# A change to a kernel

A Trainium2 kernel in raw Bass. Each change is traced through the code before it is run; then its result is given, and at the end why.

## The inputs

From the reference program:

~~~python
kernel_name = 'mk_macaron_d1_jaxref_r4_acb5e0'
_drawn_inputs = setup_inputs
def setup_inputs(seed: int=0):
    np.random.seed(seed)
    _w = jnp.asarray
    def _L0_attn_setup():
        import jax, jax.numpy as jnp
        import numpy as np
        B, S, D, H = (2, 512, 256, 16)
        DK = D // H
        NEG = -65504.0
        key = jax.random.key(seed)
        ks = jax.random.split(key, 5)
        scale = 1.0 / np.sqrt(D)
        return {'x': jax.random.normal(ks[0], (B, S, D), dtype=jnp.float32), 'W_q': jax.random.normal(ks[1], (D, D), dtype=jnp.float32) * scale, 'W_k': jax.random.normal(ks[2], (D, D), dtype=jnp.float32) * scale, 'W_v': jax.random.normal(ks[3], (D, D), dtype=jnp.float32) * scale, 'W_o': jax.random.normal(ks[4], (D, D), dtype=jnp.float32) * scale}
    _L0_attn_in = _L0_attn_setup()
    def _L0_ffn_setup():
        import jax, jax.numpy as jnp
        import numpy as np
        B, S, D = (4, 1024, 256)
        H = 1024
        RH = 256
        E = 16
        K = 2
        NS = 1
        def _swiglu(x, w1, w2, w3):
            return jax.nn.silu(x @ w1) * (x @ w2) @ w3
        key = jax.random.key(seed)
        ks = jax.random.split(key, 9)
        s = 0.02
        return {'x': jax.random.normal(ks[0], (B, S, D), dtype=jnp.float32), 'router_w': jax.random.normal(ks[1], (D, E), dtype=jnp.float32) * s, 'expert_bias': jnp.zeros((E,), dtype=jnp.float32), 'shared_w1': jax.random.normal(ks[2], (NS, D, H), dtype=jnp.float32) * s, 'shared_w2': jax.random.normal(ks[3], (NS, D, H), dtype=jnp.float32) * s, 'shared_w3': jax.random.normal(ks[4], (NS, H, D), dtype=jnp.float32) * s, 'routed_w1': jax.random.normal(ks[5], (E, D, RH), dtype=jnp.float32) * s, 'routed_w2': jax.random.normal(ks[6], (E, D, RH), dtype=jnp.float32) * s, 'routed_w3': jax.random.normal(ks[7], (E, RH, D), dtype=jnp.float32) * s}
    _L0_ffn_in = _L0_ffn_setup()
    _d = {'L0_attn_x': _L0_attn_in['x'], 'L0_attn_W_q': _L0_attn_in['W_q'], 'L0_attn_W_k': _L0_attn_in['W_k'], 'L0_attn_W_v': _L0_attn_in['W_v'], 'L0_attn_W_o': _L0_attn_in['W_o'], 'L0_ffn_router_w': _L0_ffn_in['router_w'], 'L0_ffn_expert_bias': _L0_ffn_in['expert_bias'], 'L0_ffn_shared_w1': _L0_ffn_in['shared_w1'], 'L0_ffn_shared_w2': _L0_ffn_in['shared_w2'], 'L0_ffn_shared_w3': _L0_ffn_in['shared_w3'], 'L0_ffn_routed_w1': _L0_ffn_in['routed_w1'], 'L0_ffn_routed_w2': _L0_ffn_in['routed_w2'], 'L0_ffn_routed_w3': _L0_ffn_in['routed_w3']}
    _x0 = _d['L0_attn_x']
    _d['L0_attn_x'] = jax.random.normal(jax.random.fold_in(jax.random.key(seed), 1), (8, 512, 256), dtype=_x0.dtype)
    del _x0
    return _d
def setup_inputs(seed=0):
    import zlib
    import numpy as np
    out = dict(_drawn_inputs(seed))
    spreads = {'L0_ffn_expert_bias': (0.0, 0.54)}
    factors = {'L0_ffn_router_w': 5.86,
     'L0_ffn_routed_w1': 4.339,
     'L0_ffn_routed_w2': 4.295,
     'L0_ffn_routed_w3': 4.292}
    for name, (base, spread) in spreads.items():
        noise = np.random.default_rng([zlib.crc32(name.encode()), seed]).standard_normal(out[name].shape)
        drawn = base * np.exp(spread * noise) if base else spread * noise
        out[name] = jnp.asarray(drawn.astype(out[name].dtype))
    for name, factor in factors.items():
        out[name] = (out[name] * factor).astype(out[name].dtype)
    return out
~~~

## The kernel

This version passes the check below. Parts that the changes do not touch are left out, as marked.

~~~python
import math
from contextlib import ExitStack
import concourse.bass as bass
from concourse import mybir
P = 128
F32 = mybir.dt.float32
F32R = mybir.dt.float32r
BF16 = mybir.dt.bfloat16
I32 = mybir.dt.int32
U32 = mybir.dt.uint32
ALU = mybir.AluOpType
ACT = mybir.ActivationFunctionType
AX = mybir.AxisListType
CT = 4
CHUNK = CT * P
# ... lines 16 to 21 left out
        self.B, self.S, self.D = x.shape
        self.T = self.B * self.S
        self.NT = self.T // P
        self.NC = self.T // CHUNK
        self.KD = self.D // P
# ... lines 27 to 30 left out
        self.JS = self.SH // P
# ... lines 32 to 36 left out
class Mem:
# ... lines 38 to 43 left out
    def over(self, name, shape, dt=F32):
        with self.nc.sbuf_tensor(self.tag + name, shape, dt) as at:
            return at
    def sem(self, name):
        return self.nc.alloc_semaphore(self.tag + name)
    def sems(self, name, n):
        return [self.sem(f"{name}{i}") for i in range(n)]
def norm_first(nc, z, g, dram, pre, x_src):
    with ExitStack() as ctx:
        m = Mem(nc, ctx, "nf_")
        used = [0]
        def part(shape):
# ... lines 56 to 62 left out
        xnT = part([2, z.KD, CHUNK])
# ... lines 64 to 93 left out
        a_lo = m.sem("a_lo")
        a_out = m.sem("a_out")
        KD, E = z.KD, z.E
        att = pre.att
        PIECES = pieces(z, raw12, raw3, pre)
        block = ctx.enter_context(nc.Block())
        @block.sync
        def _(sp):
# ... lines 102 to 105 left out
            def store(c, c2, u, more):
# ... lines 107 to 116 left out
                sp.dma_start(dram.xnT[:, :, bass.ds(c * CHUNK, CHUNK)], xnT[:, u]).then_inc(xn_out[u], 16)
# ... lines 118 to 131 left out
            for i, w in enumerate((dram.W_q, dram.W_k, dram.W_v)):
                sp.dma_start(att.wraw[:, :, i], w.rearrange("(k p) n -> p k n", p=P)).then_inc(a_in, 16)
# ... lines 134 to 138 left out
            sp.wait_ge(a_lo, 8 * KD + 1)
            sp.sem_inc(g.held, 1)
            sp.dma_start(dram.wqk, att.wqk[:].bitcast(F32).rearrange("p h k g n -> p (h k g n)")).then_inc(a_out, 16)
            sp.dma_start(dram.wv, att.wv[:].bitcast(F32).rearrange("p h k n -> p (h k n)")).then_inc(a_out, 16)
            for u in range(2):
                sp.wait_ge(xn_out[u], 32 * (z.NC // 2))
# ... lines 145 to 147 left out
        def _(dve):
            def tile(c, t):
                return x[:, bass.ds(c * (CT * z.D) + t * z.D, z.D)]
            def moments(c, c2, u):
# ... lines 152 to 155 left out
                dve.sem_inc(g.held, 1)
# ... lines 157 to 176 left out
            def low_weights(j):
                k, half = j // 2, j % 2
                dve.wait_ge(a_hi, 2 * j + 2)
                for i in range(2):
                    nc.vector.tensor_tensor(columns(att, 1, k, i, half), given(att, k, i, half),
                                            columns(att, 0, k, i, half), ALU.subtract).then_inc(a_lo, 2)
# ... lines 183 to 190 left out
            nc.vector.tensor_tensor(att.wv[:, 1], att.wraw[:, :, 2], att.wv[:, 0], ALU.subtract).then_inc(a_lo, 1)
# ... lines 192 to 195 left out
        def _(pool):
# ... lines 197 to 206 left out
            def low_piece(i):
                raw, parts = PIECES[i]
                pool.wait_ge(w_hi, i + 1)
                nc.gpsimd.tensor_tensor(parts[:, 1], raw, parts[:, 0], ALU.subtract).then_inc(w_lo, 1)
# ... lines 211 to 228 left out
            nc.gpsimd.tensor_tensor(pre.xparts[:, 1, 1], xnT[:, 0], pre.xparts[:, 1, 0], ALU.subtract).then_inc(x_lo, 1)
# ... lines 230 to 275 left out
        def _(act):
            def chunk(c, c2, u, first):
# ... lines 278 to 281 left out
                nc.scalar.copy(xnT[:, u], psT[:, u]).then_inc(xnT_in, 1)
            def high_piece(i):
                raw, parts = PIECES[i]
                act.wait_ge(w_in[i], 16)
                nc.scalar.copy(parts[:, 0], raw).then_inc(w_hi, 1)
            chunk(0, 0, 0, True)
            act.wait_ge(xnT_in, 1)
            nc.scalar.copy(pre.xparts[:, 1, 0], xnT[:, 0]).then_inc(x_hi, 1)
# ... lines 290 to 292 left out
            for c in range(2, z.NC):
# ... lines 294 to 296 left out
                if c == 2:
                    act.wait_ge(a_in, 48)
                    nc.scalar.mul(att.wraw[:, :, 0], att.wraw[:, :, 0], QSCALE).then_inc(a_scaled, 1)
                    act.wait_ge(a_scaled, 1)
                elif c < 7:
                    k, half = (c - 3) // 2, (c - 3) % 2
                    for i in range(2):
                        nc.scalar.copy(columns(att, 0, k, i, half), given(att, k, i, half)).then_inc(a_hi, 1)
                    if c == 6:
                        nc.scalar.copy(att.wv[:, 0], att.wraw[:, :, 2]).then_inc(a_hi, 1)
# ... lines 307 to 312 left out
def piece_source(z, dram, i):
    if i < 4:
        h, w = i // 2, i % 2
        src = (dram.shared_w1, dram.shared_w2)[w].rearrange("(k p) n -> p k n", p=P)
# ... lines 317 to 319 left out
HEADS, HEAD = 16, 16
GROUP = 4
GROUPS = HEADS // GROUP
GROUP_ROWS = GROUP * HEAD
KEEP = 4
QSCALE = float(HEAD) ** -0.5
def attention_memory(z, m):
    a = Names()
    n = z.E * (z.KD * 2 * z.RH + z.KR * z.D)
    a.ew = m.over("ew", [P, n])
    a.whi = m.over("whi", [P, n], F32R)
    a.kT = m.sb("kT", [P, KEEP, GROUP, CHUNK], F32R)
# ... lines 332 to 338 stand in the diff
    a.stat = m.sb("stat", [P, 2, CT, 6])
    a.mv = m.sb("mv", [P, 2, CT, 2])
    a.veps = m.sb("veps", [P, 2, CT])
    a.rstd = m.sb("rstd", [P, 2, CT])
    used = 12288 + 4096 + 2048 + 1024 + z.KD * 3 * z.D + z.KD * 2 * 2 * GROUPS * GROUP_ROWS + 2 * z.KD * z.D + 80
    m.sb("rest", [P, n - used])
    return a
def second_memory(z, m):
# ... lines 347 to 349 left out
    own.xq = m.over("xq", [P, 4, CT // 2, z.D])
# ... lines 351 to 362 left out
def attention_rows(z, m):
# ... lines 364 to 385 left out
    r.pick = m.sb("pick", [2, 2, CHUNK])
    r.identb = m.sb("identb", [P, P], BF16)
    r.maskq = m.sb("maskq", [P, GROUP, P], BF16)
# ... lines 389 to 391 left out
    used = 4096 + 1024 + 2 * 128 + 512 + 1024 + 512 + 3 * 1024 + 80 + 5 * 1024 + 64 + 256 + 2 * 256 + 15 * CHUNK
    m.sb("rest", [P, n - used])
    return r
# ... lines 395 to 400 stand in the diff
def given(a, k, i, half):
    return a.wraw[:, k, i, :].rearrange("p (g j a d) -> p g a d j", g=GROUPS, j=2, a=2)[:, :, half]
def shared_parts(z, m):
# ... lines 404 to 406 left out
    pre.sw3 = m.sb("sw3", [P, 2, z.JS, z.D], F32R)
    pre.hparts = m.sb("hparts", [P, 2, 2, CHUNK], F32R)
    pre.xq = m.over("xq", [P, 4, CT // 2, z.D])
    pre.xq_w = m.over("xq_w", [P, EW])
    pre.xq_lo = m.over("xq_lo", [P, EW], F32R)
# ... lines 412 to 418 left out
def feed_forward(nc, z, g, dram, tag, x_src, pre, post, out):
    KD, KR, E, NT, RH = z.KD, z.KR, z.E, z.NT, z.RH
    TE = NT * E
    NB, NC = z.NB, z.NC
    BEHIND = NC - 3 if pre is None else NC - 2
# ... lines 424 to 429 left out
    exact = not fill
    with ExitStack() as ctx:
# ... lines 432 to 435 left out
        else:
            att = pre.att
# ... lines 438 to 482 left out
        AN = 5 if exact else 4
# ... lines 484 to 489 left out
        psR, psC = bank[6], bank[7]
# ... lines 491 to 499 left out
        else:
            raw_in = m.sems("raw_in", 7)
            hi_made = m.sem("hi_made")
            lo_made = m.sem("lo_made")
            lo_st = m.sems("lo_st", 7)
            hi_st = m.sem("hi_st")
            a_w_in = m.sem("a_w_in")
            a_x_in = m.sems("a_x_in", 2)
            y_scaled = m.sem("y_scaled")
            a_st = m.sem("a_st")
            a_var = m.sem("a_var")
            a_dev = m.sem("a_dev")
# ... lines 512 to 517 stand in the diff
        xr_ld = m.sems("xr_ld", 2)
        sh_st = m.sems("sh_st", 2)
        scored = m.sem("scored")
        rt = m.sem("rt")
        picked = m.sem("picked")
# ... lines 523 to 535 left out
        xb_ld = m.sems("xb_ld", NC - BEHIND)
        xq_ld = m.sems("xq_ld", 4)
        scat = m.sems("scat", 4)
        all_scat = m.sem("all_scat")
        xs_ld = m.sems("xs_ld", 4)
# ... lines 541 to 547 left out
        y_st = m.sems("y_st", 4)
        acc_ld = m.sems("acc_ld", AN)
        y_ld = m.sems("y_ld", GS)
# ... lines 551 to 559 left out
        lo_ld = m.sems("lo_ld", RING)
        lo_ready = m.sem("lo_ready")
        summed = m.sem("summed")
        acc_st = m.sems("acc_st", AN)
# ... lines 564 to 567 left out
        def steps(eng, body, unrolled=False):
# ... lines 569 to 572 left out
            if not unrolled:
                with eng.Fori(0, (E - 2) // 2) as turn:
                    for part in range(2):
                        for r in range(4):
                            body(turn * 2 + (part + 2), r, lambda lag: True, part)
# ... lines 578 to 584 left out
            return PLACE[:e].count(PLACE[e])
        def place(e):
            if PLACE[e] == 6:
# ... lines 588 to 594 stand in the diff
            for c in range(BEHIND):
                body(c, c // 2, U(c), c == 0, False)
        def chunks_behind(eng, body):
            for c in range(BEHIND, NC):
                body(c, c // 2, U(c), c == BEHIND, c == NC - 1)
        @block.sync
        def _(sp):
            def load_x(c):
                sp.dma_start(rawx[:], dram.xnT[:, :, bass.ds(c * CHUNK, CHUNK)]).then_inc(rawx_ld, 16)
# ... lines 604 to 606 left out
            def store(c, u):
                sp.wait_ge(sh_done, c * 4 + 8)
                sp.sem_inc(g.held, 1)
                sp.dma_start(dram.sh[bass.ds(c * CHUNK, CHUNK), :].rearrange("(t p) d -> p t d", p=P), xr[:, u]
                             ).then_inc(sh_st[u], 16)
            if exact:
                sp.wait_ge(tail.o_ev, tail.TG)
# ... lines 614 to 624 left out
            def load_expert(e):
                if used_before(e):
                    sp.wait_ge(lo_st[PLACE[e]], 16 * used_before(e))
                to, _ = place(e)
                w12 = to[:, 0:W12].rearrange("p (k n) -> p k n", k=KD)
                w3 = to[:, W12:].rearrange("p (k n) -> p k n", k=KR)
                for dst, src in ((w12[:, :, 0:RH], dram.routed_w1), (w12[:, :, RH:], dram.routed_w2),
                                 (w3, dram.routed_w3)):
                    sp.dma_start(dst, src[e].rearrange("(k p) n -> p k n", p=P)).then_inc(raw_in[PLACE[e]], 16)
            def store_low(e):
                sp.wait_ge(lo_made, 2 * e + 2)
                sp.sem_inc(g.held, 1)
                _, lo = place(e)
                sp.dma_start(dram.wparts[e * P:(e + 1) * P, EW:], lo.bitcast(F32)).then_inc(lo_st[PLACE[e]], 16)
# ... lines 639 to 648 left out
            def fetch(q, r):
                sp.wait_ge(tx_done, q * 4 + r + 1)
                sp.sem_inc(g.held, 1)
# ... lines 652 to 658 left out
            if exact:
# ... lines 660 to 665 left out
                sp.dma_start(tail.rec[:], dram.rec[1].rearrange("h (o n) -> h o n", o=1)
                             .to_broadcast([HEADS // KD, HEAD, CHUNK])).then_inc(tail.rec_in, 16)
# ... lines 668 to 670 left out
                sp.wait_ge(tail.o_ld[1], 16 * tail.TAKEN * (tail.TG // 2))
# ... lines 672 to 681 left out
                sp.dma_start(dram.xnT[:, :, bass.ds(C * CHUNK, CHUNK)], tail.xnT2[:]).then_inc(tail.xnT2_st, 16)
# ... lines 683 to 685 left out
                sp.wait_ge(tail.x2_st, 16 * NC)
                sp.wait_ge(tail.xn2_st, 16 * NC)
                sp.wait_ge(tail.xnT2_st, 16 * NC)
# ... lines 689 to 772 left out
            sp.wait_ge(h_lo, BEHIND * z.JS - 1)
# ... lines 774 to 776 left out
            sp.wait_ge(b_done, BEHIND * z.JS)
# ... lines 778 to 785 left out
            sp.wait_ge(h_lo, BEHIND * z.JS)
# ... lines 787 to 807 left out
            def load_acc(c):
                sp.dma_start(acc[:, c % AN], dram.sh[bass.ds(c * CHUNK, CHUNK), :].rearrange("(t p) d -> p t d", p=P)
                             ).then_inc(acc_ld[c % AN], 16)
            def store_out(c, src, sem):
# ... lines 812 to 822 left out
            if BEHIND + 2 < NC:
                sp.wait_ge(x_lo, BEHIND + 2)
                load_x(BEHIND + 2)
            load_y(3)
            if not exact:
                sp.dma_start(att.wqk[:].bitcast(F32).rearrange("p h k g n -> p (h k g n)"), dram.wqk).then_inc(a_w_in, 16)
# ... lines 829 to 834 stand in the diff
                        load_y(c + GS)
                    if c + AN < BEHIND:
                        sp.wait_ge(acc_st[c % AN], 16)
                        load_acc(c + AN)
                        if not exact:
                            sp.dma_start(att.x1[:, 1 - c], out[bass.ds(c * CHUNK, CHUNK), :]
                                         .rearrange("(t p) d -> p t d", p=P)).then_inc(a_x_in[c], 16)
                else:
                    sp.wait_ge(sh_done, c * CT + CT + 4)
                    store_out(c, xb[:, c - BEHIND], out_st if exact else g.last_st)
            for u in range(AN):
                sp.wait_ge(acc_st[u], 16 * (1 + (u + AN < BEHIND)))
            if exact:
                sp.wait_ge(out_st, 16 * (NC - BEHIND))
            else:
                sp.wait_ge(a_x_in[1], 16)
                sp.wait_ge(a_w_in, 32)
        @block.gpsimd
        def _(pool):
# ... lines 854 to 858 left out
            def send(h):
                pool.wait_ge(xq_ld[h % 4], 16 * (h // 4 + 1))
                pool.sem_inc(g.held, 1)
# ... lines 862 to 877 left out
            if fill:
# ... lines 879 to 883 left out
                pool.sem_inc(g.held, 1)
            pool.wait_ge(placed, 1)
            pool.sem_inc(g.held, 1)
            for h in range(NH):
                send(h)
                if h >= 1 and h + 3 < NH:
                    pool.wait_ge(scat[(h - 1) % 4], per * ((h - 1) // 4 + 1))
                    if exact and h + 3 == NH - 2:
                        pool.wait_ge(tail.xn2_st, 16 * NC)
# ... lines 893 to 897 left out
            for i in range(NB):
                pool.wait_ge(y_done, i + 3)
                pool.sem_inc(g.held, 1)
# ... lines 901 to 906 left out
            if not exact:
                pool.wait_ge(a_var, 1)
                nc.gpsimd.tensor_tensor(att.veps[:, 0, :], att.mv[:, 0, :, 1], g.eps[:, 0:CT], ALU.add).then_inc(a_dev, 1)
                pool.wait_ge(a_dev, 1)
                nc.gpsimd.tensor_tensor(att.rstd[:, 0, :], att.veps[:, 0, :], g.mhalf[:, 0:CT], ALU.pow).then_inc(a_dev, 1)
                pool.wait_ge(a_dev, 2)
                nc.gpsimd.tensor_tensor(att.veps[:, 0, :], att.mv[:, 0, :, 0], att.rstd[:, 0, :], ALU.mult
# ... lines 914 to 919 stand in the diff
                act.wait_ge(rawx_ld, c * 16)
                nc.scalar.copy(xparts[:, u, 0], rawx[:]).then_inc(x_hi, 1)
            def scores():
                nc.scalar.activation(score.rearrange("p t e -> p (t e)"), g.logits[:], ACT.Sigmoid).then_inc(scored, 1)
            if not exact:
                scores()
            act.sem_inc(x_hi, 1)
            def end(n):
                if n == 5:
                    for k in range(KD):
                        act.wait_ge(t2_full, k + 1)
                        nc.scalar.copy(tail.xnT2[:, k, :], (psR, psC)[k][:]).then_inc(t2_free, 1)
            def ahead(s):
                for c in range(NC):
                    if s == SCALE_AT[c]:
                        act.wait_ge(y_ld[c % GS], 16 * (c // GS + 1))
                        for t in range(CT):
# ... lines 937 to 952 stand in the diff
                        act.wait_ge(weighed, 1)
                    if e >= 10:
# ... lines 955 to 958 left out
                nc.scalar.copy(whi[:, e * EW + half * EP:e * EW + (half + 1) * EP], raw[:, half * EP:(half + 1) * EP]
                               ).then_inc(hi_made, 1)
            def chunk(c, c2, u, fresh, last):
                for j in range(z.JS):
                    n = c * z.JS + j
# ... lines 964 to 971 left out
                    nc.scalar.copy(hparts[:, j % 2, 0], hid[:, j % 2]).then_inc(h_hi, 1)
# ... lines 973 to 981 left out
            def step(q, r, has, u):
# ... lines 983 to 991 left out
                if has(1):
                    act.wait_ge(th_done, i)
                    nc.scalar.copy(hrP[:, (r - 1) % 2, 0], rTh[:, 0:KR * P]).then_inc(hT_hi, 1)
            def high_x(i, s):
                act.wait_ge(tx_done, i + 5)
                act.wait_ge(rup_done, i + 1)
                nc.scalar.copy(xsP[:, s, 0], rTx[:, 0:KD * P]).then_inc(xT_hi, 1)
# ... lines 999 to 1002 left out
        def _(dve):
# ... lines 1004 to 1013 left out
            def low_x(u, c):
                dve.wait_ge(x_hi, c + 1)
                v.tensor_tensor(xparts[:, u, 1], rawx[:], xparts[:, u, 0], ALU.subtract).then_inc(x_lo, 1)
# ... lines 1017 to 1030 left out
            def second():
                first_of(1, one2)
                link(v.tensor_tensor(both[:], one1, one2, ALU.add))
                dve.sem_inc(picked, 1)
# ... lines 1035 to 1083 left out
            def homes():
                dve.wait_ge(inv_done, NT * TOPK // QN)
                taken, part, row = (psR[:, i * NB:(i + 1) * NB] for i in range(3))
# ... lines 1087 to 1103 left out
            def residual(c):
# ... lines 1105 to 1107 left out
                else:
                    dve.wait_ge(xb_ld[c - BEHIND], 16)
                    if c == NC - 1:
                        dve.wait_ge(summed, NC)
# ... lines 1112 to 1117 left out
            def end(n):
                C = tail.C
                if n == 0:
                    for u in range(2):
                        dve.wait_ge(tail.o_ld[u], 16 * tail.TAKEN * (tail.TG // 2))
                    dve.wait_ge(tail.rec_out, 16 * 2 * C)
                    v.reciprocal(tail.turned[:, 1, :], tail.sums[:, 1, :]).then_inc(tail.rc, 1)
                elif n == 4:
                    dve.wait_ge(tail.xr_ld, 16 * NC)
                    for u in range(2):
                        dve.wait_ge(out_full, u + 1)
                        rows = tail.xres[:, 2 * u:2 * u + 2, :].rearrange("p t d -> p (t d)")
                        v.tensor_tensor(rows, rows, (psR, psC)[u][:], ALU.add).then_inc(res_done, 1)
                    dve.wait_ge(res_done, 2)
                    dve.sem_inc(g.held, 1)
# ... lines 1133 to 1135 left out
                    dve.sem_inc(g.held, 1)
# ... lines 1137 to 1139 left out
                elif n == 7:
                    dve.wait_ge(routed, 1)
                    v.tensor_copy(g.logits[:, C * (CT * E):(C + 1) * (CT * E)], psR[:, 0:CT * E]).then_inc(logit_in, 1)
# ... lines 1143 to 1190 left out
            def chunk(c, c2, u, fresh, last):
                for j in range(z.JS):
# ... lines 1193 to 1219 left out
                    v.tensor_tensor(hparts[:, j % 2, 1], hid[:, j % 2], hparts[:, j % 2, 0], ALU.subtract
                                    ).then_inc(h_lo, 1)
                    for half in range(NC * TOPK):
                        if COMBINE_AT[half] == n - BEHIND * z.JS:
                            combine(half // TOPK, half % TOPK)
                    if not exact and n >= BEHIND * z.JS:
                        ahead(n - BEHIND * z.JS)
            if exact:
                COMBINE_AT = [first + k for first in (3, 6, 8, 11, 14, 16, 19, 22) for k in range(TOPK)]
# ... lines 1229 to 1235 stand in the diff
                    dve.wait_ge(a_st, CT)
                    dve.sem_inc(g.held, 1)
# ... lines 1238 to 1247 stand in the diff
                dve.wait_ge(hi_made, 2 * e + half + 1)
                v.tensor_tensor(lo[:, own], raw[:, own], whi[:, e * EW + half * EP:e * EW + (half + 1) * EP],
                                ALU.subtract).then_inc(lo_made, 1)
            def combine(c, k):
                base = acc[:, c % AN] if c < BEHIND else xb[:, c - BEHIND]
                if k == 0:
                    if c < BEHIND:
                        dve.wait_ge(acc_ld[c % AN], 16)
                    else:
                        dve.wait_ge(xb_ld[c - BEHIND], 16)
                        if c < NC - 1:
                            dve.wait_ge(sh_done, c * CT + CT + 4)
                    dve.wait_ge(y_ld[c % GS], 16 * (c // GS + 1))
                else:
                    dve.wait_ge(mid, c * CT + CT)
                if k == 1 and not exact:
                    dve.wait_ge(y_scaled, c + 1)
                    v.tensor_tensor(base, base, yg[:, c % GS, :, 1, :], ALU.add).then_inc(summed, 1)
# ... lines 1266 to 1272 left out
                if k == 1:
                    ins.then_inc(summed, 1)
# ... lines 1275 to 1296 left out
            def low_rows(i, s):
                dve.wait_ge(xT_hi, i + 1)
                v.tensor_tensor(xsP[:, s, 1], rTx[:, 0:KD * P], xsP[:, s, 0], ALU.subtract).then_inc(xT_lo, 1)
# ... lines 1300 to 1305 left out
        def _(pe):
            pe.sem_inc(tx_done, 4)
            pe.sem_inc(rup_done, 2)
            def rank():
                pe.wait_ge(picked, 1)
                marks = both[:].rearrange("p t e -> p (t e)")
                pe.matmul(psR[:, 0:TE], g.before[:, :], marks, start=True, stop=True)
                pe.matmul(psC[:, 0:TE], g.ones[:, :], marks, start=True, stop=True).then_inc(ranked, 1)
            def pack():
                pe.wait_ge(blocked, 1)
                pe.matmul(psC[0:1, 0:WORDS], bexp[:, 1:2], g.pack[:, 0:WORDS], start=True, stop=True).then_inc(packed, 1)
# ... lines 1317 to 1374 left out
            def chunk(c, c2, u, fresh, last):
                pe.wait_ge(x_lo, c + 1)
                for j in range(z.JS):
                    up(c, u, j, fresh)
                    if exact:
                        end(c * z.JS + j)
                    if c * z.JS + j == R0 + 5:
                        rank()
                    if c * z.JS + j == (R0 + 10 if exact else 11):
                        pack()
# ... lines 1385 to 1391 stand in the diff
                                ins = pe.transpose((psR, psC)[k][:, t * P:(t + 1) * P],
                                                   att.xn[:, t, k * P:(k + 1) * P], g.ident[:, :])
                            ins.then_inc(a_turned, 1)
# ... lines 1395 to 1398 left out
                    elif not fresh:
                        down(c - 1, z.JS - 1, False)
                    word = c * z.JS + j - (BEHIND - 2) * z.JS
# ... lines 1402 to 1460 left out
            pe.wait_ge(h_done, BEHIND * z.JS + 1)
# ... lines 1462 to 1472 left out
            down(NC - 1, z.JS - 1, False)
def residents(nc, z, ctx):
    m = Mem(nc, ctx)
    g = Names()
# ... lines 1477 to 1482 stand in the diff
    g.ident = m.sb("ident", [P, P])
    g.before = m.sb("before", [P, P], BF16)
# ... lines 1485 to 1499 left out
def scratch(nc, z):
    d = Names()
    d.xn = nc.dram_tensor("xn_rows", [z.T, z.D], F32).ap()
    d.xnT = nc.dram_tensor("xn_turned", [P, z.KD, z.T], F32).ap()
    d.x1 = nc.dram_tensor("x1_rows", [z.T, z.D], F32).ap()
    d.x2 = nc.dram_tensor("x2_rows", [z.T, z.D], F32).ap()
    d.rec = nc.dram_tensor("one_over_sums", [2, 8, CHUNK], F32).ap()
    d.wqk = nc.dram_tensor("queries_and_keys_in_parts", [P, 2 * z.KD * GROUPS * 2 * GROUP_ROWS], F32).ap()
    d.wv = nc.dram_tensor("values_in_parts", [P, 2 * z.KD * z.D], F32).ap()
# ... lines 1509 to 1513 left out
def attention(nc, z, g, dram, att, mine, own):
    KD, E, D = z.KD, z.E, z.D
    H, DK, HG, NG, HD = HEADS, HEAD, GROUP, GROUPS, GROUP_ROWS
    MASK = -1.0e30
    NB_ = z.B
    TG = NB_ * NG
    UN = len(UNITS1)
    LAG = 6
# ... lines 1522 to 1528 stand in the diff
    TURNS, TURNS2 = (3, 7), (1, 6)
    ROUNDS = range(-4, TG + 2)
    ASK = {(TG - 3, 4): (0, 1), (TG - 2, 4): (2, 3), (TG - 1, 4): (4, 5)}
    SPLIT = {(TG, 5): (0, 1), (TG, 6): (2, 3), (TG, 7): (4, 5)}
    def ours(i, lo, n):
        return i if lo <= i < n else None
# ... lines 1535 to 1541 stand in the diff
        return (c, t) if s == at and c is not None else None
    def turn_of(i, s):
        c = ours(i // NG + 1, 0, NB_)
        return (c, TURNS.index(s)) if i % NG == 0 and s in TURNS and c is not None and c > 0 else None
    def out_of(i, s):
        c = ours(i // NG - 1, 0, NB_)
        return (c, AT_OUT.index(s)) if i % NG == 2 and s in AT_OUT and c is not None else None
    def turn2_of(i, s):
        c = ours(i // NG - 2, 0, NB_)
# ... lines 1551 to 1565 left out
    with ExitStack() as ctx:
        m = Mem(nc, ctx, "at_")
        wqk, wv, x1, xn, xnT, qT, kT = att.wqk, att.wv, att.x1, att.xn, att.xnT, att.qT, att.kT
        stat, mv, veps, rstd = mine.stat, mine.mv, mine.veps, mine.rstd
        wo, identb, maskq, pick, hiT, loT = mine.wo, mine.identb, mine.maskq, mine.pick, mine.hiT, mine.loT
# ... lines 1571 to 1573 left out
        PIECES = pieces(z, own.raw12[:, 1], own.raw3[:, 1], own)
# ... lines 1575 to 1581 left out
        cleared = m.sem("cleared")
        mx_clear = m.sem("mx_clear")
        va_ones = m.sem("va_ones")
        picked = m.sem("picked")
        ones_in = m.sem("ones_in")
        x1_ld = m.sems("x1_ld", 2)
# ... lines 1588 to 1590 left out
        rs1 = m.sem("rs1")
        normed1 = m.sem("normed1")
        x_hi = m.sem("x_hi")
# ... lines 1594 to 1600 stand in the diff
        s2_done = m.sem("s2_done")
        ex_done = m.sem("ex_done")
        cut_done = m.sem("cut_done")
        pv_done = m.sem("pv_done")
        o_ev = m.sem("o_ev")
        o_ld = m.sems("o_ld", 2)
# ... lines 1607 to 1618 left out
        sw_in = m.sems("sw_in", 3)
# ... lines 1620 to 1623 left out
        tail.C, tail.TG, tail.TAKEN, tail.HD, tail.HG = NB_ - 1, TG, TAKEN, HD, HG
# ... lines 1625 to 1642 left out
        def _(sp):
# ... lines 1644 to 1647 left out
            def lay_out(G):
                u, s = G % 2, G % KEEP
                hi, lo = hiT[:, u, :].bitcast(F32), loT[:, u, :].bitcast(F32)
                q, k = qT[:, s].bitcast(F32), kT[:, s].bitcast(F32)
                def put(dst, src):
                    sp.dma_start(dst, src).then_inc(laid[s], 16)
                def part(qp, kp, r):
                    if qp is not None:
                        put(q[32 * r:32 * r + 32, :, :], qp[0:HD, :])
                    if kp is not None:
                        for a in range(2):
                            to = 32 * r + DK * a
                            put(k[to:to + DK, a:HG:2, :], kp[HD + 32 * a:HD + 32 * a + 32, :])
                if G >= KEEP:
                    sp.wait_ge(s2_done, (G - KEEP + 1) * UN)
                else:
                    sp.wait_ge(cleared, G + 1)
                sp.wait_ge(hi_done, G + 1)
# ... lines 1666 to 1677 left out
            def take_out(G):
# ... lines 1679 to 1682 left out
                at, to = (gr % 2) * HD, (gr % 2) * HG * 8
                sp.dma_start(av[at:at + HD, gr // 2, :], oT[0:P:2, G % 2, :]).then_inc(o_ld[G % 2], 16)
                sp.dma_start(sums[to:to + HG * 8, gr // 2, :], oT[1:P:2 * DK, G % 2, :]).then_inc(o_ld[G % 2], 16)
# ... lines 1686 to 1690 left out
            def fetch(c, k):
                sp.wait_ge(rec_out, 16 * (2 * c + k + 1))
                if 2 * c + k > 0:
                    sp.wait_ge(scaled, 2 * c + k)
                sp.dma_start(rec[:],
                             dram.rec[k].rearrange("h (o n) -> h o n", o=1).to_broadcast([H // KD, DK, CHUNK])
# ... lines 1697 to 1702 stand in the diff
            sp.dma_start(kT[ROWS:LAST_ROWS].bitcast(F32).rearrange("p s (g a) n -> p (s g) (a n)", a=2),
                         pick[:].rearrange("p (o a) n -> p o (a n)", o=1).to_broadcast([2, KEEP * HG // 2, 2 * CHUNK])
                         ).then_inc(ones_in, 16)
            for i in ROUNDS:
                c, gr = i // NG, i % NG
                for s in range(UN):
# ... lines 1709 to 1723 left out
                    if (i, s) in ASK:
# ... lines 1725 to 1728 left out
                        if (i, s) == (TG - 3, 4):
                            sp.dma_start(raw0[:], dram.xnT[:, :, 0:CHUNK]).then_inc(x0_in, 16)
                    if gr == 1 and s == 10 and 0 <= c - 2 < NB_:
                        for k in range(KD):
                            sp.wait_ge(*gone("turn2", (c - 2, k)))
                        sp.dma_start(dram.xnT[:, :, bass.ds((c - 2) * CHUNK, CHUNK)], xnT2[:]).then_inc(xnT2_st, 16)
# ... lines 1735 to 1750 left out
        def _(pool):
            p = nc.gpsimd
            def cut(G, n):
# ... lines 1754 to 1757 left out
                pool.sem_inc(g.held, 1)
# ... lines 1759 to 1766 left out
            def normalize(i, t, dst, src):
                return p.tensor_scalar(dst[:, t, :], src[:, t, :], mv[:, i, t, 0:1], rstd[:, i, t:t + 1],
                                       ALU.subtract, ALU.mult)
            def normalize1(c, t):
                if t == 0:
# ... lines 1772 to 1777 stand in the diff
            def normalize2(c, t):
                if t == 0:
                    pool.wait_ge(rs2, c + 1)
# ... lines 1781 to 1785 left out
                    ins.then_inc(normed2, 1)
            n = [0]
            def done(ins):
# ... lines 1789 to 1797 stand in the diff
            done(p.memset(identb[:], 0.0))
            done(p.affine_select(out=identb[:], in_=identb[:], compare_op=ALU.not_equal, fill=1.0,
                                 base=0, pattern=[[-1, P]], channel_multiplier=1))
            done(p.memset(maskq[:], 0.0))
# ... lines 1802 to 1809 stand in the diff
                for s in range(UN):
                    u = i * UN + s - LAG
                    if 0 <= u < TG * UN:
# ... lines 1813 to 1822 left out
        def _(act):
# ... lines 1824 to 1832 left out
            def high(G):
                act.wait_ge(*full("proj", G))
                if G >= 2:
                    act.wait_ge(laid[(G - 2) % KEEP], 16 * LAID * ((G - 2) // KEEP + 1))
                s_.copy(hiT[:, G % 2, :], bank("proj", G)[:]).then_inc(hi_done, 1)
                if G < AHEAD:
                    hi, lo = hiT[:, G % 2, :].bitcast(F32), loT[:, G % 2, :].bitcast(F32)
                    q, k = qT[:, G].bitcast(F32), kT[:, G].bitcast(F32)
                    act.wait_ge(hi_done, G + 1)
                    act.wait_ge(cleared, G + 1)
                    s_.dma_start(q[32:64, :, :], hi[0:HD, :]).then_inc(laid[G], 16)
                    for a in range(2):
                        to = 64 + DK * a
                        s_.dma_start(k[to:to + DK, a:HG:2, :], hi[HD + 32 * a:HD + 32 * a + 32, :]).then_inc(laid[G], 16)
                    act.wait_ge(*gone("proj", G))
                    s_.dma_start(q[64:96, :, :], lo[0:HD, :]).then_inc(laid[G], 16)
# ... lines 1849 to 1855 left out
            def high_x(c, k):
# ... lines 1857 to 1859 left out
                s_.copy(xnT[:, 1 - c % 2, 0, k, :], bank("turn", (c, k))[:]).then_inc(x_hi, 1)
            def copy_o(G):
# ... lines 1862 to 1864 left out
                s_.copy(oT[:, G % 2, :], psO[:]).then_inc(o_ev, 1)
            def turned2(c, k):
# ... lines 1867 to 1870 left out
                s_.copy(xnT2[:, k, :], bank("turn2", (c, k))[:]).then_inc(sem, 1)
            def high_weights(piece):
                raw, parts = PIECES[piece]
# ... lines 1874 to 1879 stand in the diff
                    if 0 <= u < TG * UN:
                        exponentials(u // UN, u % UN)
                    if proj_of(i, s) is not None:
# ... lines 1883 to 1885 left out
                    if s == AT_WEIGH and 0 <= i - 1 < TG:
# ... lines 1887 to 1893 left out
                    if (i, s) == (TG, 9):
                        act.wait_ge(x0_in, 16)
                        act.wait_ge(s2_done, TG * UN)
                        s_.copy(own.xparts[:, 0, 0], raw0[:]).then_inc(x0_hi, 1)
        @block.vector
        def _(dve):
            v = nc.vector
            def moments(i, src, part, count, var):
                for t in range(part * CT // 2, (part + 1) * CT // 2):
                    v.bn_stats(stat[:, i, t, :], src[:, t, :]).then_inc(st, 1)
# ... lines 1904 to 1906 left out
                dve.sem_inc(g.held, 1)
# ... lines 1908 to 1926 left out
            def low(G):
                dve.wait_ge(hi_done, G + 1)
                sem, _ = gone("proj", G)
                v.tensor_tensor(loT[:, G % 2, :], bank("proj", G)[:], hiT[:, G % 2, :], ALU.subtract).then_inc(sem, 1)
# ... lines 1931 to 1968 left out
            for i in ROUNDS:
                c, gr = i // NG, i % NG
                for s in range(UN):
# ... lines 1972 to 1991 left out
                    for piece in SPLIT.get((i, s), ()):
                        raw, parts = PIECES[piece]
# ... lines 1994 to 2000 left out
        def _(pe):
# ... lines 2002 to 2006 left out
            def score1(G, n):
# ... lines 2008 to 2013 left out
                if n == 0:
                    pe.wait_ge(laid[G % KEEP], 16 * LAID * (G // KEEP + 1))
# ... lines 2016 to 2041 left out
            def turn_max(G):
# ... lines 2043 to 2046 left out
                pe.transpose(bank("max", G)[:, 0:P], mx[:, G % 2, :], g.ident[:, :]).then_inc(sem, 1)
# ... lines 2048 to 2146 left out
def macaron_kernel(nc, x, W_q, W_k, W_v, W_o, router_w, expert_bias, shared_w1, shared_w2, shared_w3,
# ... lines 2148 to 2156 left out
    with ExitStack() as ctx:
# ... lines 2158 to 2161 left out
        with ExitStack() as both:
            att = attention_memory(z, Mem(nc, both, "fa_"))
# ... lines 2164 to 2191 left out
~~~

## The check

Each version is built for the chip and then run in the instruction-level simulator with its race detector on. The run must end, and the outputs must be finite and agree with the reference within bounds. A version can fail by a data race, a semaphore race, a deadlock, NaN or inf, wrong values, a read of memory that it has not written, or a refusal by the build. The simulator fills memory that was never written with NaN and refuses most reads of bytes that still belong to an earlier tile.

## Change 1, to the kernel above

~~~diff
--- before.py
+++ after.py
@@ -332,7 +332,9 @@
     a.qT = m.sb("qT", [P, KEEP, GROUP // 2, CHUNK], F32R)
     a.xnT = m.sb("xnT", [P, 2, 2, z.KD, CHUNK], F32R)
     a.x1 = m.sb("x1", [P, 2, CT, z.D])
+    a.p1 = m.over("p1", [P, 2, CHUNK], F32R)
     a.xn = m.sb("xn", [P, CT, z.D])
+    a.p0 = m.over("p0", [P, 2, CHUNK], F32R)
     a.wraw = m.sb("wraw", [P, z.KD, 3, z.D])
     a.wqk = m.sb("wqk", [P, 2, z.KD, GROUPS, 2 * GROUP_ROWS], F32R)
     a.wv = m.sb("wv", [P, 2, z.KD, z.D], F32R)
@@ -395,6 +397,28 @@
 FREE = 16016
 UNITS1 = [(0, 0, 4), (1, 0, 2), (1, 2, 2)] + [(t, h, 1) for t in (2, 3) for h in range(GROUP)]
 UNITS2 = [(t, h, 1) for t in (0, 1) for h in range(GROUP)] + [(2, 0, 2), (2, 2, 2), (3, 0, 4)]
+ROWS = 3 * 2 * HEAD
+def lay_keys(eng, sem, att, s, parts, part, r):
+    src, k = parts[:, part, :].bitcast(F32), att.kT[:, s].bitcast(F32)
+    for a in range(2):
+        to = 32 * r + HEAD * a
+        lo = GROUP_ROWS + 32 * a
+        eng.dma_start(k[to:to + HEAD, a:GROUP:2, :], src[lo:lo + 32, :]).then_inc(sem, 16)
+def lay_queries(eng, sem, att, s, parts, part, r):
+    q = att.qT[:, s].bitcast(F32)
+    eng.dma_start(q[32 * r:32 * r + 32, :, :], parts[:, part, :].bitcast(F32)[0:GROUP_ROWS, :]).then_inc(sem, 16)
+def lay_half(eng, sem, att, s, parts, part):
+    if part == 0:
+        lay_queries(eng, sem, att, s, parts, 0, 0)
+        lay_keys(eng, sem, att, s, parts, 0, 0)
+    else:
+        lay_keys(eng, sem, att, s, parts, 1, 1)
+def lay_other(eng, sem, att, s, parts, part):
+    if part == 0:
+        lay_queries(eng, sem, att, s, parts, 0, 1)
+        lay_keys(eng, sem, att, s, parts, 0, 2)
+    else:
+        lay_queries(eng, sem, att, s, parts, 1, 2)
 def columns(a, part, k, i, half):
     lo = GROUP_ROWS * i + 32 * half
     return a.wqk[:, part, k, :, lo:lo + 32].rearrange("p g (d j) -> p g d j", j=2)
@@ -512,6 +536,11 @@
             a_normed = m.sem("a_normed")
             a_turned = m.sem("a_turned")
             a_hi = m.sem("a_hi")
+            a_lo = m.sem("a_lo")
+            a_clear = m.sem("a_clear")
+            p_full = m.sem("p_full")
+            p_hi = m.sem("p_hi")
+            p_lo = m.sem("p_lo")
         rawx_ld = m.sem("rawx_ld")
         x_hi = m.sem("x_hi")
         x_lo = m.sem("x_lo")
@@ -588,7 +617,7 @@
                 return own.xq_w[:], own.xq_lo[:]
             at = (10 + PLACE[e]) * EW
             return ewf[:, at:at + EW], whi[:, at:at + EW]
-        SCALE_AT = [2, 4, 5, 7, 8, 9, 10, 12]
+        SCALE_AT = [2, 4, 5, 7, 8, 9, 11, 13]
         def U(c):
             return (c + BEHIND + 1) % 2
         def chunks_before(eng, body):
@@ -829,6 +858,13 @@
                 sp.dma_start(att.wv[:].bitcast(F32).rearrange("p h k n -> p (h k n)"), dram.wv).then_inc(a_w_in, 16)
             for c in range(NC):
                 sp.wait_ge(summed, c + 1)
+                if not exact and c == NC - 1:
+                    sp.wait_ge(a_clear, 2)
+                    sp.wait_ge(acc_st[0], 32)
+                    sp.wait_ge(p_hi, 1)
+                    lay_half(sp, g.laid[0], att, 0, att.p0, 0)
+                    sp.wait_ge(p_lo, 1)
+                    lay_half(sp, g.laid[0], att, 0, att.p0, 1)
                 if c < BEHIND:
                     store_out(c, acc[:, c % AN], acc_st[c % AN])
                     if c + GS < NC:
@@ -914,6 +950,16 @@
                                         ).then_inc(a_dev, 1)
                 pool.wait_ge(a_dev, 3)
                 nc.gpsimd.tensor_scalar(att.veps[:, 0, :], att.veps[:, 0, :], -1.0, None, ALU.mult).then_inc(a_dev, 1)
+                pool.wait_ge(summed, 6)
+                pool.sem_inc(g.held, 1)
+                for s in range(2):
+                    nc.gpsimd.memset(att.kT[0:ROWS, s].bitcast(F32), 0.0).then_inc(a_clear, 1)
+                pool.wait_ge(a_clear, 2)
+                pool.wait_ge(acc_st[0], 32)
+                pool.wait_ge(p_hi, 1)
+                lay_other(pool, g.laid[0], att, 0, att.p0, 0)
+                pool.wait_ge(p_lo, 1)
+                lay_other(pool, g.laid[0], att, 0, att.p0, 1)
         @block.scalar
         def _(act):
             def split_x(c, u):
@@ -937,16 +983,20 @@
                             ins = nc.scalar.mul(yg[:, c % GS, t, 1, :], yg[:, c % GS, t, 1, :],
                                                 g.gate[:, c * CT + t:c * CT + t + 1, 1])
                         ins.then_inc(y_scaled, 1)
-                if s == 11:
+                if s == 10:
                     act.wait_ge(a_dev, 4)
                     for t in range(CT):
                         ins = nc.scalar.activation(att.xn[:, t, :], att.x1[:, 1, t, :], ACT.Identity,
                                                    bias=att.veps[:, 0, t:t + 1], scale=att.rstd[:, 0, t:t + 1])
                     ins.then_inc(a_normed, 1)
-                elif s == 13:
+                elif s == 12:
                     for k in range(KD):
                         act.wait_ge(a_turned, k + 1)
                         nc.scalar.copy(att.xnT[:, 1, 0, k, :], (psR, psC)[k][:]).then_inc(a_hi, 1)
+                elif s >= 14:
+                    G = s - 14
+                    act.wait_ge(p_full, G + 1)
+                    nc.scalar.copy((att.p0, att.p1)[G][:, 0, :], (psR, psC)[G][:]).then_inc(p_hi, 1)
             def high_part(e, half):
                 if half == 0:
                     if e == 0:
@@ -1229,7 +1279,7 @@
             else:
                 COMBINE_AT = [2, 3, 4, 5, 5, 6, 7, 8, 10, 10, 11, 11, 12, 12, 13, 14]
             def ahead(s):
-                if s == 9:
+                if s == 8:
                     dve.wait_ge(a_x_in[0], 16)
                     for t in range(CT):
                         v.bn_stats(att.stat[:, 0, t, :], att.x1[:, 1, t, :]).then_inc(a_st, 1)
@@ -1238,10 +1288,16 @@
                     for t in range(CT):
                         ins = v.bn_aggr(att.mv[:, 0, t, :], att.stat[:, 0, t, :])
                     ins.then_inc(a_var, 1)
-                elif s == 14:
+                elif s == 13:
                     for k in range(KD):
                         dve.wait_ge(a_hi, k + 1)
-                        v.tensor_tensor(att.xnT[:, 1, 1, k, :], (psR, psC)[k][:], att.xnT[:, 1, 0, k, :], ALU.subtract)
+                        v.tensor_tensor(att.xnT[:, 1, 1, k, :], (psR, psC)[k][:], att.xnT[:, 1, 0, k, :], ALU.subtract
+                                        ).then_inc(a_lo, 1)
+                elif s >= 14:
+                    G = s - 14
+                    dve.wait_ge(p_hi, G + 1)
+                    v.tensor_tensor((att.p0, att.p1)[G][:, 1, :], (psR, psC)[G][:], (att.p0, att.p1)[G][:, 0, :],
+                                    ALU.subtract).then_inc(p_lo, 1)
             def low_part(e, half):
                 raw, lo = place(e)
                 own = slice(half * EP, (half + 1) * EP)
@@ -1385,7 +1441,18 @@
                     part = c * z.JS + j - INVERT_AT - 2
                     if part >= 0 and part % 2 == 0 and part // 2 < PARTS:
                         invert(part // 2)
-                    if not exact and c * z.JS + j == BEHIND * z.JS + 12:
+                    G = c * z.JS + j - (BEHIND * z.JS + 14)
+                    if not exact and G >= 0:
+                        pe.wait_ge(a_lo, KD)
+                        pe.wait_ge(a_w_in, 32)
+                        i = 0
+                        for xp, wp in ((0, 0), (0, 1), (1, 0)):
+                            for k in range(KD):
+                                ins = pe.matmul((psR, psC)[G][:], att.wqk[:, wp, k, G, :], att.xnT[:, 1, xp, k, :],
+                                                start=(i == 0), stop=(i == 3 * KD - 1))
+                                i += 1
+                        ins.then_inc(p_full, 1)
+                    if not exact and c * z.JS + j == BEHIND * z.JS + 11:
                         pe.wait_ge(a_normed, 1)
                         for k in range(KD):
                             for t in range(CT):
@@ -1477,6 +1544,7 @@
     g.held = m.sem("held")
     g.filled = m.sem("filled")
     g.last_st = m.sem("last_st")
+    g.laid = m.sems("laid", KEEP)
     g.zero = m.sb("zero", [P, z.D])
     g.rw = m.sb("rw", [P, z.KD, z.E])
     g.bias = m.sb("bias", [P, z.E])
@@ -1522,7 +1590,8 @@
     RING1, RING2, RINGX = 3, 2, 2
     SLOTS = UN + 4
     LAID, TAKEN = 9, 2
-    ROWS, LAST_ROWS = 3 * 2 * DK, 3 * 2 * DK + 2
+    LAST_ROWS = ROWS + 2
+    MADE = 2
     AHEAD = 3
     AT_MAX, AT_PROJ, AT_WEIGH = 2, 4, 8
     AT_TURN, AT_SEND, AT_FETCH, AT_OUT = 1, 2, 4, (2, 6)
@@ -1535,7 +1604,7 @@
     def max_of(i, s):
         return ours(i, 0, TG) if s == AT_MAX else None
     def proj_of(i, s):
-        return ours(i + AHEAD, 0, TG) if s == AT_PROJ else None
+        return ours(i + AHEAD, MADE, TG) if s == AT_PROJ else None
     def value_of(i, s):
         ahead, at, t = {2: (1, 9, 0), 3: (1, 9, 1), 0: (0, 9, 2), 1: (0, 2, 3)}[i % NG]
         c = ours(i // NG + ahead, 0, NB_)
@@ -1594,7 +1663,7 @@
         hi_done = m.sem("hi_done")
         aux_full = m.sems("aux_full", RINGX)
         aux_free = m.sems("aux_free", RINGX)
-        laid = m.sems("laid", KEEP)
+        laid = g.laid
         s1_done = m.sem("s1_done")
         mx_done = m.sem("mx_done")
         max_ld = m.sems("max_ld", 2)
@@ -1697,6 +1766,8 @@
                              ).then_inc(rec_in, 16)
             for u in range(2):
                 sp.sem_inc(x1_ld[u], 16)
+            for part in range(2):
+                lay_half(sp, laid[1], att, 1, att.p1, part)
             sp.dma_start(wo[:], dram.W_o.rearrange("(k p) n -> p k n", p=P)).then_inc(wo_in, 16)
             load_res(0)
             sp.wait_ge(picked, 1)
@@ -1772,6 +1843,8 @@
                     pool.wait_ge(rs1, c + 1)
                     if c >= 2:
                         pool.wait_ge(*full("turn", (c - 1, KD - 1)))
+                    if c == 1:
+                        pool.wait_ge(laid[1], 16 * LAID)
                 ins = normalize(0, t, xn, x1[:, 1 - c % 2])
                 if t == CT - 1:
                     ins.then_inc(normed1, 1)
@@ -1789,9 +1862,6 @@
                 n[0] += 1
                 ins.then_inc(made, 1)
                 pool.wait_ge(made, n[0])
-            p.tensor_copy(pick[:], g.ident[0:2, 0:2].rearrange("p (a o) -> p a o", o=1).to_broadcast([2, 2, CHUNK])
-                          ).then_inc(picked, 1)
-            p.memset(kT[0:ROWS, 0].bitcast(F32), 0.0).then_inc(cleared, 1)
             pool.sem_inc(eps1, 1)
             pool.sem_inc(rs1, 1)
             pool.sem_inc(normed1, 1)
@@ -1802,8 +1872,11 @@
             done(p.affine_select(out=maskq[:], in_=maskq[:], compare_op=ALU.is_ge, fill=MASK,
                                  base=0, pattern=[[0, HG], [-1, P]], channel_multiplier=1))
             pool.sem_inc(consts, 1)
-            for s in range(1, KEEP):
+            pool.sem_inc(cleared, MADE)
+            for s in range(MADE, KEEP):
                 p.memset(kT[0:ROWS, s].bitcast(F32), 0.0).then_inc(cleared, 1)
+            p.tensor_copy(pick[:], g.ident[0:2, 0:2].rearrange("p (a o) -> p a o", o=1).to_broadcast([2, 2, CHUNK])
+                          ).then_inc(picked, 1)
             p.memset(va[:, :, :, :, 1:2 * DK:2], 1.0).then_inc(va_ones, 1)
             for i in ROUNDS:
                 c, gr = i // NG, i % NG
@@ -1874,6 +1947,9 @@
                 act.wait_ge(sw_in[piece // 2], 32)
                 s_.copy(parts[:, 0], raw).then_inc(sw_hi, 1)
             act.sem_inc(x_hi, KD)
+            act.sem_inc(hi_done, MADE)
+            for part in range(2):
+                lay_other(act, laid[1], att, 1, att.p1, part)
             for i in ROUNDS:
                 for s in range(UN):
                     u = i * UN + s - LAG
~~~

### Trace

1. The hunks in order.
 - `attention_memory`: `p1` laid over `xn`, `p0` laid over `wraw`.
 - Module level: `ROWS`, `lay_keys`, `lay_queries`, `lay_half`, `lay_other`, writing `kT[:, s]` and `qT[:, s]`.
 - `feed_forward` semaphores: `a_lo`, `a_clear`, `p_full`, `p_hi`, `p_lo`.
 - `SCALE_AT`: its last two entries move by one.
 - SP: at `c == NC - 1`, half the layout of slot 0.
 - Pool: memset of `kT` slots 0 and 1, then the other half for slot 0.
 - ACT: steps 11, 13 become 10, 12; steps 14, 15 copy psR, psC to `p0`, `p1`.
 - DVE: steps 9, 14 become 8, 13 with `a_lo`; steps 14, 15 make low parts.
 - PE: projections at 14, 15; transposes move from 12 to 11.
 - `residents`: `g.laid`. `attention`: `MADE = 2`, `proj_of` starts at 2, slot 1 laid at the start, a wait in `normalize1`, `pick` built later, `cleared` and `hi_done` advanced by `MADE`.

2. Overlays. `over` opens and closes the allocation, so the next `sb` takes the same address. `p1` is 2*512*4 = 4096 bytes and `xn` is 4*256*4 = 4096: exact. `p0` is 4096 bytes inside `wraw`'s 2*3*256*4 = 6144. Nothing grows.

3. Step numbers. T = 4096, so NC = 8; with `pre` present BEHIND = 6. JS = 1024/128 = 8, so n runs 48..63 and s = 0..15. G = s - 14 is 0 or 1.

4. Does the chain still move forward? DVE 8 sets `a_var`; Pool brings `a_dev` to 4; ACT 10 sets `a_normed`; PE 11 transposes after its `up`, `a_turned` 2; ACT 12 gives `a_hi` 2; DVE 13 gives `a_lo` 2; PE 14 waits `a_lo, KD` = 2. ACT 14 waits `p_full` 1, DVE 14 `p_hi` 1. Every visible wait looks to an earlier step or to an engine ahead in the same step. DVE 8 needs `a_x_in[0]`, which SP issues in its c = 0 turn after `summed` 1, made at DVE step 3. No cycle is visible.

5. Scaling against combining. Second combines fall at DVE steps 3, 5, 6, 8, 10, 11, 12, 14; scaling is at ACT steps 2, 4, 5, 7, 8, 9, 11, 13. The last, c = 7, needs `load_y(7)`. If GS is 4, that load follows `summed` 4 at step 8. No stall follows from the moved entries.

6. PSUM. Can PE at step 14 overwrite psR while it is being read? DVE's subtraction follows `a_hi`, and `a_lo` 2 covers both banks' readers. At step 15 PE writes psC while ACT and DVE may read psR: different banks, so no collision by the Trainium skill's PSUM page. Each group has six matmuls, the first with `start`, output 128 x 512 fp32, one bank. Other late users of psR and psC near step 11, if any, are in lines left out.

7. Operands of the projection. `att.wqk[:, wp, k, G, :]` is 128 x 128, and `att.xnT[:, 1, xp, k, :]` is 128 x 512. Pairs are high-high, high x with low w, low x with high w. Slot 1 is chunk 0, as `1 - c % 2` says. Weights arrive by two DMAs, and `a_w_in` 32 waits for both. The DVE subtraction has only one PSUM input; the other is SBUF. Legal.

8. `p1` is over `xn`: is `xn` still being transposed? ACT already waited `a_turned` 2, and its step 15 also waits `p_full` 2. DVE follows `p_hi` 2. Those bytes are free. `p0`'s bytes in the expert area lie between `xn` and `wqk`. They were expert high parts; expert steps precede these chunks on PE. Whether some other buffer is mapped there is in lines left out.

9. Clearing `kT` slots 0 and 1 during the feed-forward. Which live buffer could own these bytes? The mapping of `yg` and `acc` is left out, but sizes suggest it: a `yg` slot is 4*2*256*4 = 8192 bytes, as is a `kT` slot; an `acc` slot is 4096, as is a `qT` slot. Under that mapping slots 0 and 1 last serve chunks 4 and 5. Pool waits `summed, 6`, so DVE has finished both, and ACT's scaling precedes through `y_scaled`. `acc[:, 0]` is stored for c = 0 and c = 4, giving `acc_st[0]` = 32, which SP and Pool both await before writing `qT[:, 0]`. The waits fit the mapping.

10. Clear before layout: Pool's own DMA must not overtake its memset. `pool.wait_ge(a_clear, 2)` covers it, and SP has the same wait. Slot 1 is laid in the next block, after Pool passed `a_clear` 2 in the earlier one.

11. Contents and count. `lay_half` makes q0, two k0, two k1: five DMAs. `lay_other` makes q1, two k2, q2: four. Nine times 16 is 144 = 16*LAID. Rows 0, 32, 64 pair qhi-khi, qhi-klo, qlo-khi; the old code likewise put high q at 32, high k at 64 and low q at 64. Key source rows are 64 + 32a through +32 into 16 rows times heads a, a+2: 32*512 elements on both sides.

12. Can a partial count satisfy a `laid` wait? By the DMA page only the full increment means landed; 144 needs all nine. The next layout of slot 0 is G = 4, after `s2_done` UN, which needs the first layout. The same holds for slot 1, so increments of two rounds cannot mix.

13. Source reads. SP and Pool wait `p_hi` 1 for part 0 and `p_lo` 1 for part 1. SP reaches this after `summed` 8, made at DVE 14 ahead of `ahead(14)`. Its remaining duty is the last store, so no engine visibly needs SP first. Slot 1's source parts come from the preceding block; the kernel relies on block order to hand over `xnT` too.

14. Does `normalize1` destroy `p1` before it is copied? Its first run is c = 1, and at t = 0 Pool waits `laid[1], 16 * LAID`. SP and ACT issue their slot 1 DMAs before their rounds, behind no visible wait. Closed without a cycle.

15. Counters in attention. `cleared` jumps to 2, then memsets of slots 2 and 3 give 3 and 4; G = 2 waits 3. `hi_done` starts at 2 and `high(2)` makes 3, as `low(2)` expects. `high(2)` waits `laid[0]` 144, which comes. `pick` is copied before `picked`; SP waits `picked` before the DMA to rows 96 and 97, which no memset touches. The `full`/`gone` tables for "proj" are in left-out lines; nothing printed still asks for G 0 or 1. `ROWS` is 96 as before and is global, not rebound locally.

16. Semaphore total: five more for the first feed-forward, and the four of `laid`, moved to `residents`, are now held during it too. The total cannot be formed from the printed lines.

17. Weighing. No fault was found. The riskiest access is the early write of slot 0 of `kT` and `qT` during the feed-forward, closed by `pool.wait_ge(summed, 6)`, `a_clear` 2 and `acc_st[0]` 32. Remaining doubt sits in the unseen ring tables, overlays and PSUM use around step 11. The forecast is a pass.

Verdict before the run: it passes the check (chance of passing: 77 in 100).

### Result

The version failed with a data race.

~~~text
RaceCondition: Single-core race (core 0)
READ(fa_ew) without proper synchronization with prior op WRITE(fa_ew) that updates f1_acc_ld1 to 32, but this READ only waited on f1_acc_ld1 >= 16. The prior op is SDMA packets on HWDGE queue of SP (qSPDynamicHW) engines 0,1,2,3,4,5,6,7,8,9,10,11,12,13,14,15 (#174 on engine 0).
Prior Instruction I-1013 :  SP DMACopy wait:S[f1_acc_st1]>=16 out=[dt.float32@fa_ew_set+9216:[[24576, 128], [256, 4], [1, 256]]] in=[dt.float32@x_plus_shared_set+655360:[[256, 128], [32768, 4], [1, 256]]] queue=qSPDynamicHW mode=Copy oob_is_err=True cce_op=AluOpType.bypass single_packet=False ant_dge_precooked=True  update:S[f1_acc_ld1]+=16
Current Instruction I-3617 : DVE TensorScalarPtr wait:S[f1_y_ld1]>=32 out=[dt.float32@fa_ew_set+9216:[[24576, 128], [1, 256]]] in=[dt.float32@fa_ew_set+2048:[[24576, 128], [1, 256]], dt.float32@gate_set+40:[[64, 128], [2, 1]], dt.float32@fa_ew_set+9216:[[24576, 128], [1, 256]]] op0=AluOpType.mult reverse0=False op1=AluOpType.add reverse1=False apply_transpose=False is_tensor_scalar_addr=False is_scalar_tensor_tensor=True is_tensor_tensor_scan=False negate_second_output=False  update:S[f1_mid]++1
Prior Instruction Traceback:
  File
~~~

## Why change 1 failed

Another version passed the same check. Against the failing version:

~~~diff
--- before.py
+++ after.py
@@ -862,9 +862,11 @@
                     sp.wait_ge(a_clear, 2)
                     sp.wait_ge(acc_st[0], 32)
                     sp.wait_ge(p_hi, 1)
-                    lay_half(sp, g.laid[0], att, 0, att.p0, 0)
-                    sp.wait_ge(p_lo, 1)
-                    lay_half(sp, g.laid[0], att, 0, att.p0, 1)
+                    for part in range(2):
+                        if part == 1:
+                            sp.wait_ge(p_lo, 1)
+                        lay_half(sp, g.laid[0], att, 0, att.p0, part)
+                        lay_other(sp, g.laid[0], att, 0, att.p0, part)
                 if c < BEHIND:
                     store_out(c, acc[:, c % AN], acc_st[c % AN])
                     if c + GS < NC:
@@ -954,12 +956,6 @@
                 pool.sem_inc(g.held, 1)
                 for s in range(2):
                     nc.gpsimd.memset(att.kT[0:ROWS, s].bitcast(F32), 0.0).then_inc(a_clear, 1)
-                pool.wait_ge(a_clear, 2)
-                pool.wait_ge(acc_st[0], 32)
-                pool.wait_ge(p_hi, 1)
-                lay_other(pool, g.laid[0], att, 0, att.p0, 0)
-                pool.wait_ge(p_lo, 1)
-                lay_other(pool, g.laid[0], att, 0, att.p0, 1)
         @block.scalar
         def _(act):
             def split_x(c, u):
@@ -1308,7 +1304,7 @@
                 base = acc[:, c % AN] if c < BEHIND else xb[:, c - BEHIND]
                 if k == 0:
                     if c < BEHIND:
-                        dve.wait_ge(acc_ld[c % AN], 16)
+                        dve.wait_ge(acc_ld[c % AN], 16 * (c // AN + 1))
                     else:
                         dve.wait_ge(xb_ld[c - BEHIND], 16)
                         if c < NC - 1:
~~~

`combine` opens with `dve.wait_ge(acc_ld[c % AN], 16)` for every chunk below `BEHIND`. With AN = 4 and BEHIND = 6, chunk 5 reuses slot 1: `load_acc(5)` raises `acc_ld[1]` from 16 to 32, but the first load already satisfies 16. I-1013 is that load (655360 = 5*512*256) and I-3617 is `combine(5, 0)` (`gate_set+40` = 5*4*2).

The weak wait stands in the passing kernel too. What protected it there was likely indirect. `SCALE_AT[6]` was 10, so ACT waited `y_ld[2]` >= 32 at step 10. If GS is 4, as `f1_y_ld1` >= 32 suggests, SP issued that load after `load_acc(5)`, and DVE followed ACT's step before combining chunk 5 at step 11. The change makes it 11, likely too late. The message does not name this chain.

`16 * (c // AN + 1)` demands 32 for chunks 4 and 5 and cures the fault. The repair also moves `lay_other` for slot 0 from Pool to SP, which does not touch this wait. The deciding rule comes from the message, and the DMA page agrees: only the full increment shows that the data landed. A chip has no ordering either and could add into stale rows, though the load is issued steps earlier. The old chain may have held on a chip, because that page's strongly ordered increments cover earlier writes of the same SDMA engine; `load_y`'s shape is left out.

The trace in hindsight. Step 5 stopped short. Its sentence on the moved `SCALE_AT` entries, "No stall follows from the moved entries", is not contradicted by the run, but it tests only for deadlock. It never asked which data orderings those ACT waits had carried into DVE.

No step quoted `dve.wait_ge(acc_ld[c % AN], 16)`. Step 9 counted `acc_st[0]` up to 32 for chunks 0 and 4, so the reuse of acc slots was in view, yet the matching load count was not compared. The printed `if c + AN < BEHIND:` and `load_acc(c + AN)` give slots 0 and 1 a second load, which a wait for 16 cannot cover. Chunk 4 still has DVE's own `a_x_in[0]` wait, for a load that SP issues after `load_acc(4)`. Chunk 5 has no such wait on DVE before step 11: its companion `a_x_in[1]` is awaited only by SP at the end. That asymmetry, with the entry moving from 10 to 11 beside combines at 11, 11, pointed to the race. Step 17 was therefore wrong to name the early write of slot 0 as the riskiest access and to place the remaining doubt in unseen tables, overlays and PSUM use: the weak wait and the second load were both printed.

To carry over. When a change moves a step that waits on a DMA, list the later reads that relied on that wait, and check each reused buffer's own load wait against the number of loads its semaphore has counted.
